# Cross-attention block with rotary positions and a ternary-weight feed-forward network

A Trainium2 kernel in raw Bass, and a series of changes to it. Each change is traced through the code, then its result is given.

The kernel runs in stages: `project` normalises the rows and builds split query and key parts, `attend` computes softmax attention, `ternarise` prepares the feed-forward weights, and `mix` and `ffn` finish the block. Within a stage each engine that takes part has its own program, and in the stages other than `ternarise` `run_steps` gives most of them some unrolled steps, a loop of `TURN = 4` steps per turn and an unrolled tail. A step handles several tiles at different ages through `at.back(...)`, and buffers are reused by `at.slot(...)`. Within a stage engines are ordered by semaphores, most of whose counts grow with the tile number. Query and key parts pass through DRAM: the sync engine stores them from `parts` in `project` and loads them again in `attend`.

## The inputs

The reference program's inputs, by name, type and shape:

~~~text
x: float32 [4, 512, 512]
ctx_1024: float32 [4, 512, 256]
fside_BxSx2_0: float32 [4, 512, 2]
L0_xattn_Wq: float32 [512, 512]
L0_xattn_Wkv: float32 [256, 1024]
L0_xattn_Wout: float32 [512, 512]
L0_xattn_bout: float32 [512]
L0_ffn_w_fc: float32 [2048, 512]
L0_ffn_w_proj: float32 [512, 2048]
~~~

## The kernel

This version passes the check below. Parts that the changes do not touch are left out, as marked.

~~~python
import math
from contextlib import ExitStack
import concourse.bass as bass
from concourse import mybir
F32 = mybir.dt.float32
BF16 = mybir.dt.bfloat16
F16 = mybir.dt.float16
ACT = mybir.ActivationFunctionType
ALU = mybir.AluOpType
AX = mybir.AxisListType
P = 128
BATCH, SEQ, DIM, CTX = 4, 512, 512, 256
HEADS, HEAD = 32, 16
FFN = 4 * DIM
ROWS = BATCH * SEQ
TILES = ROWS // P
CHUNKS = SEQ // P
KX, KC = DIM // P, CTX // P
KF = FFN // P
GH = 4
HG = HEADS // GH
GROUPS = BATCH * HG
GW = GH * HEAD
PARTS = 3
STACK = 6 * HEAD
AXES, FREQS = 2, 4
ANGLES = AXES * FREQS
LN_EPS, FFN_EPS = 1e-5, 1e-6
Q_B = 128.0
ROUNDER = 1.5 * 2.0 ** 23
TWO_PI_HIGH = 6.28125
TWO_PI_LOW = 2 * math.pi - TWO_PI_HIGH
PI_BELOW = 3.1415925
TURN = 4
class At:
# ... lines 36 to 40 left out
    def back(self, by):
        return At(self.turn, self.k - by)
    def within(self, count):
        return self.looped or 0 <= self.k < count
# ... lines 45 to 47 left out
    def slot(self, m):
        return self.k % m
def run_steps(eng, count, later, head, step):
    for s in range(head):
        step(At(0, s))
    turns = (count - head) // TURN
    with eng.Fori(0, turns) as turn:
        for u in range(TURN):
            step(At(turn, head + u))
    for s in range(head + turns * TURN, count + later):
        step(At(0, s))
def need(eng, semaphore, value):
    if not isinstance(value, int) or value > 0:
        eng.wait_ge(semaphore, value)
def need_apart(eng, semaphore, value, over):
    if not isinstance(value, int) or value > 0:
        eng.wait_ge(semaphore, value).then_inc(over, 1)
def allocators(nc, stack, stage):
    def sb(name, shape, dt):
        return stack.enter_context(nc.sbuf_tensor(f"{stage}_{name}", shape, dt))
    def pb(name, shape, dt):
        return stack.enter_context(nc.psum_tensor(f"{stage}_{name}", shape, dt))
    def sem(name):
        return stack.enter_context(nc.semaphore(f"{stage}_{name}"))
    return sb, pb, sem
def project(nc, x, ctx, pos, wq, wkv, ident, v_all, q_parts, k_parts):
    with ExitStack() as stack:
# ... lines 75 to 110 left out
        tables_step, angles_ready, sines_ready, tables_ready = (
            sem("tables_step"), sem("angles_ready"), sem("sines_ready"), sem("tables_ready"))
        stats_done, stats_ready, power_ready, rstd_ready = (
            sem("stats_done"), sem("stats_ready"), sem("power_ready"), sem("rstd_ready"))
        xn_ready, x_turned, ctx_turned, xT_saved, ctxT_saved = (
            sem("xn_ready"), sem("x_turned"), sem("ctx_turned"), sem("xT_saved"), sem("ctxT_saved"))
# ... lines 117 to 121 left out
        first_done = [sem(f"{s}_first_done") for s in "kq"]
        rest_done = [sem(f"{s}_rest_done") for s in "kq"]
        second_done = [sem(f"{s}_second_done") for s in "kq"]
        third_done = [sem(f"{s}_third_done") for s in "kq"]
        parts_stored = [sem(f"parts_stored_{i}") for i in range(2)]
        PAIR_STORES = 16 * 2 * 2 * PARTS
        waited = sem("waited")
        block = stack.enter_context(nc.Block())
        @block.sync
        def _(sp):
            x_rows = x.rearrange("b (c p) d -> (b c) p d", p=P)
            ctx_rows = ctx.rearrange("b (c p) d -> (b c) p d", p=P)
            wkv_rows = wkv.rearrange("(k p) n -> p k n", p=P)
# ... lines 135 to 146 left out
            def store(at):
                pair = at.slot(4) // 2
                for s, where in ((0, k_parts), (1, q_parts)):
                    view = where.rearrange("(b k g) t e c -> b g t e k c", b=BATCH, k=KX)
                    sp.wait_ge(second_done[s], at.n + 1)
                    sp.wait_ge(third_done[s], at.n + 1)
                    for part in range(PARTS):
                        for g in range(2):
                            sp.dma_start(view[at.quad, g, part, :, :, pair * 2 * P:(pair + 1) * 2 * P],
                                         parts[g * GW:(g + 1) * GW, pair, s, part]).then_inc(parts_stored[pair], 16)
            def step(at):
                if at.within(TILES) and not (isinstance(at.n, int) and at.n == 0):
                    load_ctx(at)
                    load_x(at)
                if at.back(6).within(TILES) and at.back(6).slot(2) == 1:
                    store(at.back(6))
            run_steps(sp, TILES, 6, 8, step)
            for pair in range(2):
                sp.wait_ge(parts_stored[pair], PAIR_STORES * BATCH)
        @block.tensor
        def _(pe):
            def turn_inputs(at):
                r = at.slot(2)
                pe.wait_ge(ctx_loaded[at.slot(TURN)], at.quad * 16 + 16)
                need(pe, ctxT_saved, at.n)
                for k in range(KC):
                    mm = nc.tensor.transpose(ctxT_bank[:, k * P:(k + 1) * P],
                                             ctx_sb[:, at.slot(TURN), k * P:(k + 1) * P], ident[:])
                mm.then_inc(ctx_turned, 1)
                pe.wait_ge(xn_ready, at.n + 1)
                need(pe, xT_saved, at.n)
                for k in range(KX):
                    mm = nc.tensor.transpose(xT_bank[:, k * P:(k + 1) * P], xn[:, r, k * P:(k + 1) * P], ident[:])
                mm.then_inc(x_turned, 1)
# ... lines 181 to 209 left out
                if at.back(3).within(TILES):
                    project_kv(at.back(3))
                if at.back(4).within(TILES):
                    turn_rotated(at.back(4))
                if at.back(3).within(TILES):
                    project_q(at.back(3))
            run_steps(pe, TILES, 4, 4, step)
        @block.vector
        def _(dve):
            def make_tables():
                flat = angle[:].rearrange("p t a f -> p (t a f)")
                done = [0]
                def then(ins, more=1):
# ... lines 223 to 251 left out
            def statistics(at):
                r = at.slot(2)
                dve.wait_ge(x_loaded[at.slot(TURN)], at.quad * 16 + 16)
                dve.bn_stats(stats[:, r], x_sb[:, at.slot(TURN)]).then_inc(stats_done, 1)
                need_apart(dve, stats_done, at.n + 1, waited)
                need_apart(dve, xn_ready, at.n - 1, waited)
                dve.bn_aggr(moments[:, r], stats[:, r]).then_inc(stats_ready, 1)
            def normalise(at):
                r = at.slot(2)
# ... lines 261 to 284 left out
            def part_now(at, s, part):
                half = at.slot(2)
                return parts[:, at.slot(4) // 2, s, part, :, half * P:(half + 1) * P]
# ... lines 288 to 296 left out
                    rope_products(at.back(3), 0)
                if at.back(4).within(TILES):
                    take_first(at.back(4), 0)
                    take_first(at.back(4), 1)
                if at.back(3).within(TILES):
                    rope_products(at.back(3), 1)
            run_steps(dve, TILES, 4, 4, step)
        @block.scalar
        def _(act):
            def part_now(at, s, part):
                half = at.slot(2)
                return parts[:, at.slot(4) // 2, s, part, :, half * P:(half + 1) * P]
            def order_weights():
# ... lines 310 to 323 left out
            def save_v(at):
                need_apart(act, v_projected, at.n + 1, waited)
                out = v_all[:].rearrange("p (b g) c e -> p b c g e", b=BATCH)[:, at.quad, at.slot(CHUNKS)]
                nc.scalar.copy(out, v_bank.rearrange("p (g e) -> p g e", g=HG)).then_inc(v_saved, 1)
            def first_two(at, s):
                pair = at.slot(4) // 2
                need(act, parts_stored[pair], at.quad * PAIR_STORES)
                act.wait_ge(turned[s], at.n + 1)
                nc.scalar.copy(part_now(at, s, 0), turned_bank[s].rearrange("p (k c) -> p k c", k=KX)
                               ).then_inc(first_done[s], 1)
                act.wait_ge(rest_done[s], at.n + 1)
                nc.scalar.copy(part_now(at, s, 1), rest[s][:].rearrange("p (k c) -> p k c", k=KX)
                               ).then_inc(second_done[s], 1)
# ... lines 337 to 346 left out
                if at.back(4).within(TILES):
                    first_two(at.back(4), 0)
                if at.back(3).within(TILES):
                    save_v(at.back(3))
                if at.back(4).within(TILES):
                    first_two(at.back(4), 1)
            run_steps(act, TILES, 4, 4, step)
        @block.gpsimd
        def _(pool):
            def spread(at):
                r = at.slot(2)
                need_apart(pool, stats_ready, at.n + 1, waited)
                need_apart(pool, xn_ready, at.n - 1, waited)
                pool.tensor_scalar(rstd[:, r, 0:1], moments[:, r, 1:2], LN_EPS, None, ALU.add).then_inc(power_ready, 1)
                pool.wait_ge(power_ready, at.n + 2)
                pool.tensor_tensor(rstd[:, r, 1:2], rstd[:, r, 0:1], half_power[:], ALU.pow).then_inc(rstd_ready, 1)
# ... lines 363 to 366 left out
            def last_part(at, s):
                half = at.slot(2)
                now = lambda part: parts[:, at.slot(4) // 2, s, part, :, half * P:(half + 1) * P]
                pool.wait_ge(second_done[s], at.n + 1)
                pool.tensor_tensor(now(2), rest[s][:].rearrange("p (k c) -> p k c", k=KX), now(1),
                                   ALU.subtract).then_inc(third_done[s], 1)
            pool.memset(half_power[:], -0.5).then_inc(power_ready, 1)
            def step(at):
                if at.within(TILES):
                    spread(at)
                if at.back(3).within(TILES):
                    sum_products(at.back(3), 0)
                if at.back(4).within(TILES):
                    last_part(at.back(4), 0)
                    last_part(at.back(4), 1)
                if at.back(3).within(TILES):
                    sum_products(at.back(3), 1)
            run_steps(pool, TILES, 4, 4, step)
def attend(nc, ident16, v_all, q_parts, k_parts, o_all):
    with ExitStack() as stack:
        sb, pb, sem = allocators(nc, stack, "attend")
        q_stack = sb("q_stack", [P, TURN, GH, SEQ], BF16)
        k_stack = sb("k_stack", [P, TURN, GH, SEQ], BF16)
        probs = sb("probs", [P, CHUNKS, GH, SEQ], F32)
        v_ones = sb("v_ones", [P, 2, CHUNKS, GH, 2 * HEAD], F32)
        maxima = sb("maxima", [P, 2, GH * CHUNKS], F32)
        neg_max = sb("neg_max", [P, 2, GH * CHUNKS], F32)
        max_parts = sb("max_parts", [P, 2, 2 * GH * CHUNKS], BF16)
        max_rows = sb("max_rows", [2 * GH * CHUNKS, 2, P], BF16)
        banks = pb("banks", [P, 8, SEQ], F32)
        score_slot = [banks[:, 0:2], banks[:, 2:4]]
        PV_BANK = banks[:, 7]
        ST_BANK = [4 + k % 3 for k in range(15)] + [5]
        ST_BEFORE = [max(j for j in range(k - 16, k) if ST_BANK[j % 16] == ST_BANK[k]) for k in range(16)]
        STACK_LOADS = 16 * 7
        stacks_loaded = [sem(f"stacks_loaded_{i}") for i in range(TURN)]
        max_loaded = [sem(f"max_loaded_{i}") for i in range(TURN)]
        ones_ready, v_staged = sem("ones_ready"), sem("v_staged")
        scores_ready, scores_read = sem("scores_ready"), sem("scores_read")
        neg_ready, high_ready, split_ready = sem("neg_ready"), sem("high_ready"), sem("split_ready")
        st_ready, exp_done = sem("st_ready"), sem("exp_done")
        pv_done, o_saved = sem("pv_done"), sem("o_saved")
        def score_use(at, j):
            first = at.n * 9 - 1 if at.looped or at.n > 0 else 0
            return first + j + (1 if j >= 2 and (at.looped or at.n > 0) else 0)
        def turn_use(at):
            return at.n * 9 + 10 - (2 if not at.looped and at.n == GROUPS - 1 else 0)
        def score_parity(at, j):
            return (9 * at.k - 1 + j + (j >= 2)) % 2 if at.looped or at.n > 0 else j % 2
        def turn_parity(at):
            return (9 * at.k + 10) % 2
        waited = sem("waited")
        block = stack.enter_context(nc.Block())
        @block.sync
        def _(sp):
            def load_stacks(at):
                slot = at.slot(TURN)
                need(sp, st_ready, (at.n - TURN + 1) * 16)
                for stack_sb, where, runs in (
                    (q_stack, q_parts, ((0, 0, 3), (3, 0, 2), (5, 0, 1))),
                    (k_stack, k_parts, ((0, 1, 1), (1, 0, 1), (2, 0, 1), (3, 0, 3))),
                ):
                    src = where[at.n].rearrange("t (d h) c -> (t d) (h c)", h=GH)
                    for to, part, count in runs:
                        sp.dma_start(
                            stack_sb[to * HEAD:(to + count) * HEAD, slot].rearrange("p h c -> p (h c)"),
                            src[part * HEAD:(part + count) * HEAD],
                        ).then_inc(stacks_loaded[slot], 16)
            def load_max(at):
                sp.wait_ge(scores_read, turn_use(at) + 1)
                sp.dma_start(
                    q_stack[STACK:STACK + 2, at.slot(TURN)].rearrange("p h (c q) -> p (h c) q", c=CHUNKS),
                    max_rows[:, at.slot(2)],
                ).then_inc(max_loaded[at.slot(TURN)], 16)
            def step(at):
                if at.within(GROUPS):
                    load_stacks(at)
                if at.back(2).within(GROUPS):
                    load_max(at.back(2))
            run_steps(sp, GROUPS, 3, 4, step)
        @block.tensor
        def _(pe):
            def scores(at, j):
                head, slot = j // 2, at.slot(TURN)
                if j == 0:
                    pe.wait_ge(stacks_loaded[slot], at.quad * STACK_LOADS + STACK_LOADS)
                need(pe, scores_read, score_use(at, j) - 1)
                for i in range(2):
                    c = j % 2 * 2 + i
                    mm = nc.tensor.matmul(score_slot[score_parity(at, j)][:, i],
                                          q_stack[0:STACK, slot, head, c * P:(c + 1) * P],
                                          k_stack[0:STACK, slot, head, :], start=True, stop=True)
                mm.then_inc(scores_ready, 1)
            def turn_max(at):
                pe.wait_ge(split_ready, at.n + 1)
                need(pe, scores_read, turn_use(at) - 1)
                out = score_slot[turn_parity(at)][0:2 * GH * CHUNKS, 0, 0:P // 2].bitcast(BF16)
                nc.tensor.transpose(out, max_parts[:, at.slot(2)], ident16[:]).then_inc(scores_ready, 1)
            def scores_turned(at, k):
                c, head, slot = k // GH, k % GH, at.slot(TURN)
                if k == 0:
                    pe.wait_ge(max_loaded[slot], at.quad * 16 + 16)
                need(pe, exp_done, at.n * 16 + ST_BEFORE[k] + 1)
                nc.tensor.matmul(banks[:, ST_BANK[k]], k_stack[0:STACK + 2, slot, head, c * P:(c + 1) * P],
                                 q_stack[0:STACK + 2, slot, head, :], start=True, stop=True).then_inc(st_ready, 1)
            def weigh_v(at, c):
# ... lines 473 to 476 left out
                for j in range(GH):
                    mm = nc.tensor.matmul(PV_BANK[32 * j:32 * j + 32], v_ones[:, at.slot(2), c, j, :],
                                          probs[:, c, j, :], start=(c == 0), stop=(c == CHUNKS - 1))
                mm.then_inc(pv_done, 1)
            pe.wait_ge(ones_ready, 2)
            def step(at):
# ... lines 483 to 502 left out
        def _(dve):
            def row_maxima(at, j):
                dve.wait_ge(scores_ready, score_use(at, j) + 1)
                if j == 0:
                    need(dve, split_ready, at.n - 1)
                dve.tensor_reduce(maxima[:, at.slot(2), 2 * j:2 * j + 2], score_slot[score_parity(at, j)],
                                  AX.X, ALU.max).then_inc(scores_read, 1)
            def save_turned(at):
                dve.wait_ge(scores_ready, turn_use(at) + 1)
                last = at.back(2)
                if last.looped or last.n >= 0:
                    dve.wait_ge(max_loaded[last.slot(TURN)], last.quad * 16 + 16)
                dve.tensor_copy(max_rows[:, at.slot(2)],
                                score_slot[turn_parity(at)][0:2 * GH * CHUNKS, 0, 0:P // 2].bitcast(BF16)
                                ).then_inc(scores_read, 1)
            dve.memset(v_ones[:], 1.0).then_inc(ones_ready, 1)
            dve.memset(k_stack[STACK:STACK + 2], 1.0).then_inc(ones_ready, 1)
            def step(at):
                for j in range(2 * GH):
                    if j == 2 and at.back(1).within(GROUPS):
                        save_turned(at.back(1))
                    if at.within(GROUPS):
                        row_maxima(at, j)
            run_steps(dve, GROUPS, 2, 4, step)
        @block.scalar
        def _(act):
            def exponentials(at, k):
                c, head = k // GH, k % GH
                act.wait_ge(st_ready, at.n * 16 + k + 1)
                if head == 0:
                    need(act, pv_done, (at.n - 1) * CHUNKS + c + 1)
                nc.scalar.activation(probs[:, c, head, :], banks[:, ST_BANK[k]], ACT.Exp,
                                     scale=1 / math.sqrt(HEAD)).then_inc(exp_done, 1)
            def save_sums(at):
                need_apart(act, pv_done, (at.n + 1) * CHUNKS, waited)
                nc.scalar.copy(o_all[:, at.n], PV_BANK).then_inc(o_saved, 1)
            def step(at):
                for k in range(16):
                    if at.back(2).within(GROUPS):
                        exponentials(at.back(2), k)
                    if k == 3 and at.back(3).within(GROUPS):
                        save_sums(at.back(3))
            run_steps(act, GROUPS, 3, 4, step)
        @block.gpsimd
        def _(pool):
            def stage_v(at):
                need(pool, pv_done, (at.n - 1) * CHUNKS)
                pool.tensor_copy(v_ones[:, at.slot(2), :, :, 0:HEAD],
                                 v_all[:, at.n].rearrange("p c (h d) -> p c h d", h=GH)).then_inc(v_staged, 1)
            def split_maxima(at):
                r, half = at.slot(2), GH * CHUNKS
                need_apart(pool, scores_read, score_use(at, 7) + 1, waited)
                pool.tensor_scalar(neg_max[:, r], maxima[:, r], -1.0, None, ALU.mult).then_inc(neg_ready, 1)
                need_apart(pool, neg_ready, at.n + 1, waited)
                if at.looped or at.n >= 2:
                    need_apart(pool, scores_ready, turn_use(at.back(2)) + 1, waited)
                pool.tensor_scalar(max_parts[:, r, 0:half], neg_max[:, r], 1.0, None, ALU.mult
                                   ).then_inc(high_ready, 1)
                pool.wait_ge(high_ready, at.n + 1)
                pool.tensor_tensor(max_parts[:, r, half:2 * half], neg_max[:, r], max_parts[:, r, 0:half],
                                   ALU.subtract).then_inc(split_ready, 1)
            pool.wait_ge(ones_ready, 1)
            def step(at):
                if at.back(2).within(GROUPS):
                    stage_v(at.back(2))
                if at.within(GROUPS):
                    split_maxima(at)
            run_steps(pool, GROUPS, 2, 4, step)
def ternarise(nc, w_fc, w_proj, ident16, fcT, projT, gammas):
    with ExitStack() as stack:
        sb, pb, sem = allocators(nc, stack, "ternarise")
        WIDTH = FFN * DIM // P
# ... lines 575 to 582 left out
        loaded = [sem(f"raw_loaded_{w}") for w in ("fc", "proj")]
        ones_ready, summed, total_ready = sem("ones_ready"), sem("summed"), sem("total_ready")
        gamma_ready, limits_ready, cut, ternary_ready = (
            sem("gamma_ready"), sem("limits_ready"), sem("cut"), sem("ternary_ready"))
        turned, saved = sem("turned"), sem("saved")
        PIECES = WIDTH // FFN
        waited = sem("waited")
        block = stack.enter_context(nc.Block())
        @block.sync
        def _(sp):
            sp.dma_start(raw[0][:].rearrange("p (o d) -> p o d", d=DIM),
                         w_fc.rearrange("(o p) d -> p o d", p=P)).then_inc(loaded[0], 16)
            sp.dma_start(raw[1][:].rearrange("p (o d) -> p o d", d=FFN),
                         w_proj.rearrange("(o p) d -> p o d", p=P)).then_inc(loaded[1], 16)
# ... lines 597 to 624 left out
        def _(pe):
            pe.wait_ge(ones_ready, 1)
            for w in range(2):
                pe.wait_ge(summed, w + 1)
                nc.tensor.matmul(banks[:, w, 0:1], ones[:], sums[:, w:w + 1], start=True, stop=True
                                 ).then_inc(total_ready, 1)
            for n in range(2 * PIECES * 2):
                pe.wait_ge(ternary_ready, n // 2 + 1)
                need(pe, saved, n - 1)
                out = banks[:, 2 + n % 2].bitcast(F16)
                w, first = n // (2 * PIECES), n % (2 * PIECES) * 8
                for i in range(8):
                    mm = nc.tensor.transpose(out[:, i * P:(i + 1) * P],
                                             ternary[w][:, (first + i) * P:(first + i + 1) * P], ident16[:])
                mm.then_inc(turned, 1)
        @block.scalar
        def _(act):
            for n in range(4 * PIECES):
                act.wait_ge(turned, n + 1)
                src = banks[:, 2 + n % 2].bitcast(F16)
                m = n % (2 * PIECES)
                if n < 2 * PIECES:
                    out = fcT[:].rearrange("p k (o q) -> p o k q", q=P)[:, 2 * m:2 * m + 2]
                    src = src.rearrange("p (o k q) -> p o k q", o=2, k=KX)
                    for o in range(2):
                        ins = nc.scalar.copy(out[:, o], src[:, o])
                else:
                    out = projT[:, m % 2 * 8:m % 2 * 8 + 8, m // 2 * P:(m // 2 + 1) * P]
                    ins = nc.scalar.copy(out, src.rearrange("p (k q) -> p k q", k=8))
                ins.then_inc(saved, 1)
            act.wait_ge(saved, 4 * PIECES)
def mix(nc, x, wout, bout, ident, ident16, o_all, gammas, x1, uT, row_scale):
    with ExitStack() as stack:
# ... lines 658 to 685 left out
        quant_step, u_step, u_ready, u_turned, uT_saved = (
            sem("quant_step"), sem("u_step"), sem("u_ready"), sem("u_turned"), sem("uT_saved"))
        waited = sem("waited")
        block = stack.enter_context(nc.Block())
        @block.sync
        def _(sp):
            x_rows = x.rearrange("b (c p) d -> (b c) p d", p=P)
            sp.dma_start(bout_sb[:], bout.rearrange("(a d) -> a d", a=1).to_broadcast([P, DIM])
                         ).then_inc(bout_loaded, 16)
            def load(at):
                need(sp, x_bias_ready, at.n - TURN + 1)
                sp.dma_start(x_in[:, at.slot(TURN)], x_rows[at.n]).then_inc(x_in_loaded[at.slot(TURN)], 16)
                need(sp, rows_ready, at.n - 1)
                c = at.slot(CHUNKS)
                sp.dma_start(o_in[:, at.slot(2)],
                             o_all[:].rearrange("p (b g) q -> p b g q", b=BATCH)[:, at.quad, :, c * P:(c + 1) * P]
                             ).then_inc(o_in_loaded[at.slot(2)], 16)
            load(At(0, 0))
            sp.dma_start(wout_sb[:], wout.rearrange("(k p) n -> p k n", p=P)).then_inc(wout_loaded, 16)
            for s in range(1, TURN):
                load(At(0, s))
            run_steps(sp, TILES - TURN, 0, 0, lambda at: load(at.back(-TURN)))
        @block.tensor
        def _(pe):
# ... lines 710 to 743 left out
                if at.back(1).within(TILES):
                    turn_attn(at.back(1))
                if at.back(4).within(TILES):
                    turn_u(at.back(4))
                if at.back(2).within(TILES):
                    project_out(at.back(2))
            run_steps(pe, TILES, 4, 4, step)
        @block.vector
        def _(dve):
            def divide(at):
                rows = rows_bank.rearrange("p a (m e) -> p (a m) e", e=2 * HEAD)
                dve.wait_ge(rows_ready, at.n + 1)
                dve.reciprocal(inverse[:], rows[:, :, HEAD]).then_inc(inverse_ready, 1)
# ... lines 757 to 761 left out
            def add_residual(at):
                dve.wait_ge(y_ready, at.n + 1)
                dve.wait_ge(x_bias_ready, at.n + 1)
                dve.tensor_tensor(x1[:, at.n], y_bank, x_bias[:, at.slot(2)], ALU.add).then_inc(x1_ready, 1)
                need_apart(dve, x1_ready, at.n + 1, waited)
                dve.bn_stats(stats[:], x1[:, at.n]).then_inc(stats_done, 1)
                need_apart(dve, stats_done, at.n + 1, waited)
                need_apart(dve, scale_ready, at.n - 1, waited)
                dve.bn_aggr(moments[:, at.slot(2)], stats[:]).then_inc(stats_ready, 1)
            def quantise(at):
                r, steps = at.slot(2), at.n * 5
                dve.wait_ge(stats_ready, at.n + 1)
                dve.tensor_scalar(centred[:], x1[:, at.n], moments[:, r, 0:1], None, ALU.subtract
                                  ).then_inc(quant_step, 1)
                dve.wait_ge(quant_step, steps + 1)
                dve.tensor_reduce(absmax[:, 0:1], centred[:], AX.X, ALU.max, apply_absolute_value=True
                                  ).then_inc(quant_step, 1)
                dve.wait_ge(quant_step, steps + 2)
                dve.reciprocal(absmax[:, 1:2], absmax[:, 0:1]).then_inc(quant_step, 1)
                dve.wait_ge(quant_step, steps + 3)
                dve.tensor_scalar(absmax[:, 2:3], absmax[:, 1:2], Q_B, None, ALU.mult).then_inc(quant_step, 1)
                dve.wait_ge(spread_ready, at.n + 1)
                dve.scalar_tensor_tensor(absmax[:, 3:4], absmax[:, 1:2], 0.0, powers[:, r, 5:6], ALU.mult, ALU.add
                                         ).then_inc(quant_step, 1)
                dve.wait_ge(quant_step, steps + 5)
                dve.tensor_scalar(u[:], centred[:], absmax[:, 2:3], Q_B, ALU.mult, ALU.min).then_inc(u_step, 1)
                dve.scalar_tensor_tensor(row_scale[:, at.n], absmax[:, 0:1], absmax[:, 3:4], gamma_128[:],
                                         ALU.mult, ALU.mult).then_inc(scale_ready, 1)
                need(dve, u_turned, at.n - 1)
                dve.wait_ge(u_step, at.n * 2 + 1)
                dve.tensor_scalar(u_parts[:, r, 0], u[:], -Q_B, None, ALU.max).then_inc(u_step, 1)
                dve.wait_ge(u_step, at.n * 2 + 2)
                dve.scalar_tensor_tensor(u_parts[:, r, 1], u[:], -Q_B, u_parts[:, r, 0], ALU.max, ALU.subtract
                                         ).then_inc(u_ready, 1)
            dve.tensor_scalar(gamma_128[:], gammas[:, 0:1], 1 / Q_B, None, ALU.mult)
            def step(at):
                if at.back(3).within(TILES):
                    quantise(at.back(3))
                if at.within(TILES):
                    divide(at)
                if at.back(2).within(TILES):
                    add_residual(at.back(2))
            run_steps(dve, TILES, 3, 4, step)
        @block.scalar
        def _(act):
            def save_attn(at):
                act.wait_ge(attn_turned, at.n + 1)
                need(act, y_ready, at.n - 1)
                nc.scalar.copy(attnT[:, at.slot(2)], attnT_bank).then_inc(attnT_saved, 1)
            def save_u(at):
                need_apart(act, u_turned, at.n + 1, waited)
                nc.scalar.copy(uT[:, at.n], uT_bank).then_inc(uT_saved, 1)
            def step(at):
                if at.back(1).within(TILES):
                    save_attn(at.back(1))
                if at.back(4).within(TILES):
                    save_u(at.back(4))
            run_steps(act, TILES, 4, 4, step)
        @block.gpsimd
        def _(pool):
            def add_bias(at):
                pool.wait_ge(x_in_loaded[at.slot(TURN)], at.quad * 16 + 16)
                need(pool, x1_ready, at.n - 1)
                pool.tensor_tensor(x_bias[:, at.slot(2)], x_in[:, at.slot(TURN)], bout_sb[:], ALU.add
                                   ).then_inc(x_bias_ready, 1)
            def spread(at):
                r = at.slot(2)
                now = lambda i: powers[:, r, i:i + 1]
                count = [0]
                def then(ins):
                    count[0] += 1
                    ins.then_inc(spread_step, 1)
                    need_apart(pool, spread_step, at.n * 6 + count[0], waited)
                need_apart(pool, stats_ready, at.n + 1, waited)
                need_apart(pool, scale_ready, at.n - 1, waited)
                then(pool.tensor_scalar(now(0), moments[:, r, 1:2], LN_EPS, None, ALU.add))
                then(pool.tensor_tensor(now(1), now(0), half_power[:], ALU.pow))
                then(pool.tensor_tensor(now(2), now(1), now(1), ALU.mult))
                then(pool.tensor_tensor(now(3), now(2), moments[:, r, 1:2], ALU.mult))
                then(pool.tensor_scalar(now(3), now(3), FFN_EPS, None, ALU.add))
                then(pool.tensor_tensor(now(4), now(3), half_power[:], ALU.pow))
                pool.tensor_tensor(now(5), now(4), now(1), ALU.mult).then_inc(spread_ready, 1)
            pool.memset(half_power[:], -0.5).then_inc(power_set, 1)
            pool.wait_ge(power_set, 1)
            pool.wait_ge(bout_loaded, 16)
            def step(at):
                if at.within(TILES):
                    add_bias(at)
                if at.back(2).within(TILES):
                    spread(at.back(2))
            run_steps(pool, TILES, 2, 4, step)
def ffn(nc, ident16, o_all, uT, row_scale, gammas, x1, fcT, projT, out):
    with ExitStack() as stack:
        sb, pb, sem = allocators(nc, stack, "ffn")
        spare = o_all[:].rearrange("p g q -> p (g q)")
        h = spare[:, 0:2 * FFN].rearrange("p (s c) -> p s c", s=2)
        h_parts = spare[:, 2 * FFN:4 * FFN].bitcast(F16).rearrange("p (s t c) -> p s t c", s=2, t=2)
# ... lines 859 to 867 left out
        banks = pb("banks", [P, 8, DIM], F32)
        fc_ready, h_ready = sem("fc_ready"), sem("h_ready")
        stats_done, stats_ready, eps_added, spread_ready, power_set = (
            sem("stats_done"), sem("stats_ready"), sem("eps_added"), sem("spread_ready"), sem("power_set"))
        quant_step, gamma_set, parts_ready, scale_ready = (
            sem("quant_step"), sem("gamma_set"), sem("parts_ready"), sem("scale_ready"))
        h_turned, hT_saved, proj_ready, y_ready = sem("h_turned"), sem("hT_saved"), sem("proj_ready"), sem("y_ready")
        out_stored = [sem(f"out_stored_{i}") for i in range(2)]
        QUARTERS = FFN // DIM
        waited = sem("waited")
        block = stack.enter_context(nc.Block())
        @block.sync
        def _(sp):
            out_rows = out.rearrange("b (c p) d -> (b c) p d", p=P)
            def store(at):
                sp.wait_ge(y_ready, at.n + 1)
                sp.dma_start(out_rows[at.n], y[:, at.slot(2)]).then_inc(out_stored[at.slot(2)], 16)
            run_steps(sp, TILES, 0, 4, store)
            for i in range(2):
                sp.wait_ge(out_stored[i], 16 * TILES // 2)
        @block.tensor
        def _(pe):
            def expand(at, o):
                need(pe, h_ready, (at.n - 1) * QUARTERS + o + 1)
                for k in range(KX):
                    for part in range(2):
                        mm = nc.tensor.matmul(banks[:, o], uT[:, at.n, (part * KX + k) * P:(part * KX + k + 1) * P],
                                              fcT[:, k, o * DIM:(o + 1) * DIM],
                                              start=(k + part == 0), stop=(k == KX - 1 and part == 1))
                mm.then_inc(fc_ready, 1)
            def turn_h(at, j):
                if j == 0:
                    pe.wait_ge(parts_ready, at.n + 1)
                need(pe, hT_saved, at.n * 4 + j - 1)
                for i in range(8):
# ... lines 903 to 920 left out
                        turn_h(before, 2 * half + 1)
                    if at.within(TILES):
                        expand(at, 2 * half)
                        expand(at, 2 * half + 1)
                if before.within(TILES):
                    contract(before)
            run_steps(pe, TILES, 2, 4, step)
        @block.scalar
        def _(act):
            def activate(at, o):
                need_apart(act, fc_ready, at.n * QUARTERS + o + 1, waited)
                if o == 0:
                    need_apart(act, parts_ready, at.n - 1, waited)
                nc.scalar.activation(h[:, at.slot(2), o * DIM:(o + 1) * DIM], banks[:, o], ACT.Gelu,
                                     scale=row_scale[:, at.n]).then_inc(h_ready, 1)
            def save_turned(at, j):
                act.wait_ge(h_turned, at.n * 4 + j + 1)
                need(act, proj_ready, at.n - 1)
                nc.scalar.copy(hT[:, at.slot(2), j].rearrange("p k r -> p (k r)"),
                               banks[:, 4 + j % 2].bitcast(F16)).then_inc(hT_saved, 1)
            def step(at):
                before = at.back(2)
                for half in range(2):
                    if before.within(TILES):
                        save_turned(before, 2 * half)
                        save_turned(before, 2 * half + 1)
                    if at.within(TILES):
                        activate(at, 2 * half)
                        activate(at, 2 * half + 1)
            run_steps(act, TILES, 2, 4, step)
        @block.vector
        def _(dve):
            def statistics(at):
                r = at.slot(2)
                for o in range(QUARTERS):
                    dve.wait_ge(h_ready, at.n * QUARTERS + o + 1)
                    dve.bn_stats(stats[:, o], h[:, r, o * DIM:(o + 1) * DIM]).then_inc(stats_done, 1)
                need_apart(dve, stats_done, at.n * QUARTERS + QUARTERS, waited)
                dve.bn_aggr(moments[:, r], stats[:].rearrange("p o s -> p (o s)")).then_inc(stats_ready, 1)
            def quantise(at):
                r, steps = at.slot(2), at.n * 7
                now = h[:, r, :]
                dve.wait_ge(stats_ready, at.n + 1)
                dve.tensor_scalar(now, now, moments[:, r, 0:1], None, ALU.subtract).then_inc(quant_step, 1)
                dve.wait_ge(quant_step, steps + 1)
                dve.tensor_reduce(absmax[:, 0:1], now, AX.X, ALU.max, apply_absolute_value=True
                                  ).then_inc(quant_step, 1)
                dve.wait_ge(quant_step, steps + 2)
                dve.reciprocal(absmax[:, 1:2], absmax[:, 0:1]).then_inc(quant_step, 1)
                dve.wait_ge(quant_step, steps + 3)
                dve.tensor_scalar(absmax[:, 2:3], absmax[:, 1:2], Q_B, None, ALU.mult).then_inc(quant_step, 1)
                dve.wait_ge(spread_ready, at.n + 1)
                dve.scalar_tensor_tensor(absmax[:, 3:4], absmax[:, 1:2], 0.0, powers[:, r, 1:2], ALU.mult, ALU.add
                                         ).then_inc(quant_step, 1)
                dve.wait_ge(quant_step, steps + 5)
                dve.tensor_scalar(now, now, absmax[:, 2:3], Q_B, ALU.mult, ALU.min).then_inc(quant_step, 1)
                dve.scalar_tensor_tensor(out_scale[:, at.slot(TURN)], absmax[:, 0:1], absmax[:, 3:4], gamma_128[:],
                                         ALU.mult, ALU.mult).then_inc(scale_ready, 1)
                need(dve, h_turned, (at.n - 1) * 4)
                dve.wait_ge(quant_step, steps + 6)
                dve.tensor_scalar(h_parts[:, r, 0], now, -Q_B, None, ALU.max).then_inc(quant_step, 1)
                dve.wait_ge(quant_step, steps + 7)
                dve.scalar_tensor_tensor(h_parts[:, r, 1], now, -Q_B, h_parts[:, r, 0], ALU.max, ALU.subtract
                                         ).then_inc(parts_ready, 1)
            def finish(at):
                r = at.slot(2)
                dve.wait_ge(proj_ready, at.n + 1)
                dve.wait_ge(scale_ready, at.n + 1)
                before = at.back(2)
                if before.looped or before.n >= 0:
# ... lines 991 to 995 left out
            def step(at):
                if at.back(3).within(TILES):
                    finish(at.back(3))
                if at.back(1).within(TILES):
                    statistics(at.back(1))
                    quantise(at.back(1))
            run_steps(dve, TILES, 3, 4, step)
        @block.gpsimd
        def _(pool):
            def spread(at):
                r = at.slot(2)
                need_apart(pool, stats_ready, at.n + 1, waited)
                need_apart(pool, scale_ready, at.n - 1, waited)
                pool.tensor_scalar(powers[:, r, 0:1], moments[:, r, 1:2], FFN_EPS, None, ALU.add
                                   ).then_inc(eps_added, 1)
                pool.wait_ge(eps_added, at.n + 1)
                pool.tensor_tensor(powers[:, r, 1:2], powers[:, r, 0:1], half_power[:], ALU.pow
                                   ).then_inc(spread_ready, 1)
            pool.memset(half_power[:], -0.5).then_inc(power_set, 1)
            pool.wait_ge(power_set, 1)
            run_steps(pool, TILES, 0, 4, spread)
def xattn_ffn(nc, x, ctx, pos, wq, wkv, wout, bout, w_fc, w_proj, out):
    q_parts = nc.dram_tensor("q_parts", [GROUPS, PARTS, GW, SEQ], BF16).ap()
    k_parts = nc.dram_tensor("k_parts", [GROUPS, PARTS, GW, SEQ], BF16).ap()
    with ExitStack() as stack:
# ... lines 1021 to 1027 left out
            def _(pool):
                for n, square in enumerate((ident, identh, identb)):
                    pool.memset(square[:], 0.0).then_inc(filled, 1)
                    pool.wait_ge(filled, 2 * n + 1)
                    pool.affine_select(out=square[:], in_=square[:], compare_op=ALU.not_equal, fill=1.0, base=0,
                                       pattern=[[-1, P]], channel_multiplier=1).then_inc(filled, 1)
        with ExitStack() as attention:
            sb2, _, _ = allocators(nc, attention, "kept")
            o_all = sb2("o_all", [P, GROUPS, SEQ], F32)
            with nc.sbuf_tensor("v_all", [P, GROUPS, CHUNKS, GW], F32) as v_all:
# ... lines 1038 to 1048 left out
_INS = ["x", "ctx_1024", "fside_BxSx2_0", "L0_xattn_Wq", "L0_xattn_Wkv", "L0_xattn_Wout", "L0_xattn_bout",
        "L0_ffn_w_fc", "L0_ffn_w_proj"]
_OUTS = [((BATCH, SEQ, DIM), "float32")]
def kernel(**inputs):
# ... lines 1053 to 1058 left out
    for name in _INS:
        a = _np.ascontiguousarray(inputs[name])
        arrays[f"in_{name}_dram"] = a
        args.append(nc.dram_tensor(f"in_{name}_dram", a.shape, _mybir.dt.from_np(a.dtype), kind="ExternalInput").ap())
    for i, (shape, dtype) in enumerate(_OUTS):
        dt = _mybir.dt.from_np(_np.dtype(dtype))
        args.append(nc.dram_tensor(f"out_{i}_dram", shape, dt, kind="ExternalOutput").ap())
# ... lines 1066 to 1070 left out
~~~

## The check

Each version is built for the chip and then run in the instruction-level simulator with its race detector on. The run must end, and the outputs must be finite and agree with the reference within bounds. A version can fail by a data race (a PSUM bank conflict among them), a semaphore race, a deadlock, NaN or inf, wrong values, a read of memory that it has not written, or a refusal by the build. The simulator fills memory that was never written with NaN and refuses most reads of bytes that still belong to an earlier tile.

## Change 1, to the kernel above

~~~diff
--- before.py
+++ after.py
@@ -125,6 +125,7 @@
         third_done = [sem(f"{s}_third_done") for s in "kq"]
         parts_stored = [sem(f"parts_stored_{i}") for i in range(2)]
         PAIR_STORES = 16 * 2 * 2 * PARTS
+        START = 1
         waited = sem("waited")
         block = stack.enter_context(nc.Block())
         @block.sync
@@ -162,7 +163,7 @@
                     store(at.back(6))
             run_steps(sp, TILES, 6, 8, step)
             for pair in range(2):
-                sp.wait_ge(parts_stored[pair], PAIR_STORES * BATCH)
+                sp.wait_ge(parts_stored[pair], PAIR_STORES * BATCH + START)
         @block.tensor
         def _(pe):
             def turn_inputs(at):
~~~

The change defines `START = 1` in `project` and adds it to the value of `parts_stored[pair]` for which the sync engine waits after its last step. Two things are to be checked: whether the increments of `parts_stored[pair]` add up to `PAIR_STORES * BATCH + START`, and whether the wait in `first_two` on `at.quad * PAIR_STORES` still matches what `store` has added by then.

`store` issues, for each of two values of `s`, three parts and two halves `g`: 12 DMAs, each with `.then_inc(parts_stored[pair], 16)`, which is 192 = `PAIR_STORES`. It runs for tiles with `slot(2) == 1`, so tiles 1, 5, 9 and 13 feed pair 0 and tiles 3, 7, 11 and 15 feed pair 1. Four stores per pair give 768. `START = 1` appears only in its definition and in the final wait; no printed line adds it to the semaphore. The total stays 768 while the wait asks for 769.

In `first_two` the wait is still `at.quad * PAIR_STORES`, at most 3 * 192 = 576. Earlier quads' stores supply exactly that, so the scalar engine goes on and every store is issued.

The sync engine then reaches `sp.wait_ge(parts_stored[pair], PAIR_STORES * BATCH + START)` for pair 0 with nothing left to raise it. It never gets to `load_stacks` in `attend`, so the tensor engine's `stacks_loaded` could never rise either. The program cannot end: a deadlock.

Verdict: it deadlocks.

Result: the version deadlocked.

~~~text
DeadlockException: Deadlock detected!
simulate(): machine quiescent with 5 timeline(s) still parked — deadlock:
  The program has branches, so an instruction said to be still to come may never run.
  Core 0: SP is stuck at I-332 (EventSemaphore, just after kernel.py:156): project_parts_stored_0 (Sem145) is 768 and must be >= 769. Everything found on this core that adds to it has run; SP I-314 (DMACopy, kernel.py:156) is the last in program order.
  Core 0: ACT is stuck at I-1333 (EventSemaphore, just before kernel.py:535): barrier_Pool_Activation_PE_DVE_SP_release (Sem97) is 0 and must be >= 1. PL I-1342 (EventSemaphore, just before kernel.py:556) would add 4, but comes 1 instruction after I-1341, where PL is stuck; 4 more instructions would add to it.
[cut]
~~~

## Change 2, to the kernel above

~~~diff
--- before.py
+++ after.py
@@ -770,7 +770,6 @@
                 dve.bn_aggr(moments[:, at.slot(2)], stats[:]).then_inc(stats_ready, 1)
             def quantise(at):
                 r, steps = at.slot(2), at.n * 5
-                dve.wait_ge(stats_ready, at.n + 1)
                 dve.tensor_scalar(centred[:], x1[:, at.n], moments[:, r, 0:1], None, ALU.subtract
                                   ).then_inc(quant_step, 1)
                 dve.wait_ge(quant_step, steps + 1)
~~~

The change removes the vector engine's wait on `stats_ready` at the start of `quantise` in `mix`. Two things are to be checked: whether the `x1` tile that `quantise` reads is already written under the earlier wait on `x1_ready`, and whether the `bn_aggr` write of `moments` has completed before the first `tensor_scalar` reads `moments[:, r, 0:1]`.

In `add_residual` the `tensor_tensor` that writes `x1[:, at.n]` carries `.then_inc(x1_ready, 1)`, and `need_apart(dve, x1_ready, at.n + 1, waited)` follows on the same engine before `bn_stats`. `quantise` for that tile comes later in the same program, so its read of `x1` is covered.

`step` calls `quantise(at.back(3))` first and `add_residual(at.back(2))` last. Tile n's `bn_aggr` therefore ends step n + 2, and step n + 3 opens with `quantise` of the same tile. With the wait gone, the vector instruction right after `bn_aggr` into `moments[:, r]` is the `tensor_scalar` that takes `moments[:, r, 0:1]` as its scalar. `bn_aggr` raises `stats_ready`, yet the vector engine does not wait on it; its `spread_ready` wait comes only after this read.

Sharing an engine does not help: the Trainium skill's page "VectorE: DVE Perf Modes" reports a `[P,1]` statistic used by the very next instruction as read stale. The subtraction races with the write of the mean, starting at tile 0.

Verdict: it fails with a data race.

Result: the version failed with a data race.

~~~text
RaceCondition: Single-core race (core 0)
READ(mix_moments) without proper synchronization with prior op WRITE(mix_moments) which is DVE instruction #520, but this READ is only synchronized with DVE instructions through #519.
Prior Instruction I-4065 : DVE BNStatsAggregate out=[dt.float32@mix_moments_set:[[4, 128], [1, 2]]] in=[dt.float32@mix_stats_set:[[6, 128], [1, 6]]]  update:S[mix_stats_ready]++1
Current Instruction I-4066 : DVE TensorScalarPtr out=[dt.float32@mix_centred_set:[[512, 128], [1, 512]]] in=[dt.float32@kept_x1_set:[[8192, 128], [1, 512]], dt.float32@mix_moments_set:[[4, 128], [1, 1]]] op0=AluOpType.subtract reverse0=False op1=AluOpType.bypass reverse1=False apply_transpose=False is_tensor_scalar_addr=False is_scalar_tensor_tensor=False is_tensor_tensor_scan=False negate_second_output=False  update:S[mix_quant_step]++1
~~~

## Change 3, to the kernel above

~~~diff
--- before.py
+++ after.py
@@ -125,6 +125,7 @@
         third_done = [sem(f"{s}_third_done") for s in "kq"]
         parts_stored = [sem(f"parts_stored_{i}") for i in range(2)]
         PAIR_STORES = 16 * 2 * 2 * PARTS
+        START = 1
         waited = sem("waited")
         block = stack.enter_context(nc.Block())
         @block.sync
@@ -162,7 +163,7 @@
                     store(at.back(6))
             run_steps(sp, TILES, 6, 8, step)
             for pair in range(2):
-                sp.wait_ge(parts_stored[pair], PAIR_STORES * BATCH)
+                sp.wait_ge(parts_stored[pair], PAIR_STORES * BATCH + START)
         @block.tensor
         def _(pe):
             def turn_inputs(at):
@@ -213,7 +214,7 @@
                     turn_rotated(at.back(4))
                 if at.back(3).within(TILES):
                     project_q(at.back(3))
-            run_steps(pe, TILES, 4, 4, step)
+            run_steps(pe, TILES, 4, 5, step)
         @block.vector
         def _(dve):
             def make_tables():
@@ -300,7 +301,7 @@
                     take_first(at.back(4), 1)
                 if at.back(3).within(TILES):
                     rope_products(at.back(3), 1)
-            run_steps(dve, TILES, 4, 4, step)
+            run_steps(dve, TILES, 4, 5, step)
         @block.scalar
         def _(act):
             def part_now(at, s, part):
@@ -327,7 +328,7 @@
                 nc.scalar.copy(out, v_bank.rearrange("p (g e) -> p g e", g=HG)).then_inc(v_saved, 1)
             def first_two(at, s):
                 pair = at.slot(4) // 2
-                need(act, parts_stored[pair], at.quad * PAIR_STORES)
+                need(act, parts_stored[pair], at.quad * PAIR_STORES + START)
                 act.wait_ge(turned[s], at.n + 1)
                 nc.scalar.copy(part_now(at, s, 0), turned_bank[s].rearrange("p (k c) -> p k c", k=KX)
                                ).then_inc(first_done[s], 1)
@@ -371,6 +372,8 @@
                 pool.tensor_tensor(now(2), rest[s][:].rearrange("p (k c) -> p k c", k=KX), now(1),
                                    ALU.subtract).then_inc(third_done[s], 1)
             pool.memset(half_power[:], -0.5).then_inc(power_ready, 1)
+            for pair in range(2):
+                pool.sem_inc(parts_stored[pair], START)
             def step(at):
                 if at.within(TILES):
                     spread(at)
@@ -381,7 +384,7 @@
                     last_part(at.back(4), 1)
                 if at.back(3).within(TILES):
                     sum_products(at.back(3), 1)
-            run_steps(pool, TILES, 4, 4, step)
+            run_steps(pool, TILES, 4, 5, step)
 def attend(nc, ident16, v_all, q_parts, k_parts, o_all):
     with ExitStack() as stack:
         sb, pb, sem = allocators(nc, stack, "attend")
@@ -747,7 +750,7 @@
                     turn_u(at.back(4))
                 if at.back(2).within(TILES):
                     project_out(at.back(2))
-            run_steps(pe, TILES, 4, 4, step)
+            run_steps(pe, TILES, 4, 5, step)
         @block.vector
         def _(dve):
             def divide(at):
@@ -801,7 +804,7 @@
                     divide(at)
                 if at.back(2).within(TILES):
                     add_residual(at.back(2))
-            run_steps(dve, TILES, 3, 4, step)
+            run_steps(dve, TILES, 3, 5, step)
         @block.scalar
         def _(act):
             def save_attn(at):
@@ -816,7 +819,7 @@
                     save_attn(at.back(1))
                 if at.back(4).within(TILES):
                     save_u(at.back(4))
-            run_steps(act, TILES, 4, 4, step)
+            run_steps(act, TILES, 4, 5, step)
         @block.gpsimd
         def _(pool):
             def add_bias(at):
@@ -849,7 +852,7 @@
                     add_bias(at)
                 if at.back(2).within(TILES):
                     spread(at.back(2))
-            run_steps(pool, TILES, 2, 4, step)
+            run_steps(pool, TILES, 2, 5, step)
 def ffn(nc, ident16, o_all, uT, row_scale, gammas, x1, fcT, projT, out):
     with ExitStack() as stack:
         sb, pb, sem = allocators(nc, stack, "ffn")
@@ -924,7 +927,7 @@
                         expand(at, 2 * half + 1)
                 if before.within(TILES):
                     contract(before)
-            run_steps(pe, TILES, 2, 4, step)
+            run_steps(pe, TILES, 2, 5, step)
         @block.scalar
         def _(act):
             def activate(at, o):
@@ -947,7 +950,7 @@
                     if at.within(TILES):
                         activate(at, 2 * half)
                         activate(at, 2 * half + 1)
-            run_steps(act, TILES, 2, 4, step)
+            run_steps(act, TILES, 2, 5, step)
         @block.vector
         def _(dve):
             def statistics(at):
@@ -999,7 +1002,7 @@
                 if at.back(1).within(TILES):
                     statistics(at.back(1))
                     quantise(at.back(1))
-            run_steps(dve, TILES, 3, 4, step)
+            run_steps(dve, TILES, 3, 5, step)
         @block.gpsimd
         def _(pool):
             def spread(at):
~~~

The change has the pool engine raise each `parts_stored[pair]` by `START`, adds `START` to both waits on it, and lengthens most heads in `project`, `mix` and `ffn` to 5. Two things are to be checked: whether the wait in `first_two` passes only after the pair's earlier stores have finished, and whether loops beginning at step 5 keep every tile's slots and thresholds.

`pool.sem_inc(parts_stored[pair], START)` runs once per pair before the pool's steps and adds 1. A `store` adds 12 * 16 = 192, and it needs `third_done`, which the pool raises later, so the 1 is always in first. At quad q, `first_two` asks for 192q + 1. The pair's next store needs `second_done` from this quad, which follows the quad's first wait on the pair, so until that wait passes DMAs can have added at most 192q. Reaching 192q + 1 there thus requires all earlier stores to be complete, and the quad's later waits on the pair come after it on the same engine. Quad 0 asks for 1, which the pool gives without waiting; the final wait of 769 equals 4 * 192 + 1.

A head of 5 makes (16 - 5) // 4 = 2 turns: steps 0 to 4, then 5 to 12, then a tail from 13 to 15 + `later`. Each step number still occurs once, in order. Looped `k` is 5 to 8, and turns add four, so `k % m` for m = 2 or 4 still matches the tile. `at.back(4)` starts at tile 1, inside the range. Counts depend on tile numbers, so engines with heads of 4 and 5 agree.

Verdict: it passes the check.

Result: the version passed the check.

## Change 4, on top of change 3

~~~diff
--- before.py
+++ after.py
@@ -301,7 +301,7 @@
                     take_first(at.back(4), 1)
                 if at.back(3).within(TILES):
                     rope_products(at.back(3), 1)
-            run_steps(dve, TILES, 4, 5, step)
+            run_steps(dve, TILES, 4, 4, step)
         @block.scalar
         def _(act):
             def part_now(at, s, part):
@@ -328,7 +328,7 @@
                 nc.scalar.copy(out, v_bank.rearrange("p (g e) -> p g e", g=HG)).then_inc(v_saved, 1)
             def first_two(at, s):
                 pair = at.slot(4) // 2
-                need(act, parts_stored[pair], at.quad * PAIR_STORES + START)
+                need(act, parts_stored[pair], at.quad * PAIR_STORES)
                 act.wait_ge(turned[s], at.n + 1)
                 nc.scalar.copy(part_now(at, s, 0), turned_bank[s].rearrange("p (k c) -> p k c", k=KX)
                                ).then_inc(first_done[s], 1)
@@ -351,7 +351,7 @@
                     save_v(at.back(3))
                 if at.back(4).within(TILES):
                     first_two(at.back(4), 1)
-            run_steps(act, TILES, 4, 4, step)
+            run_steps(act, TILES, 4, 5, step)
         @block.gpsimd
         def _(pool):
             def spread(at):
~~~

In `project` the change sets the vector engine's head to 4 and the scalar engine's to 5, and drops `START` from the wait in `first_two`. Two things are to be checked: whether the scalar steps keep their `pair` and `quad` when the loop begins at step 5, and whether `parts_stored[pair]` reaching `at.quad * PAIR_STORES` implies that all earlier stores from `parts` have finished.

The scalar engine now unrolls steps 0 to 4, loops over 5 to 12 and finishes with 13 to 19. `first_two(at.back(4), ...)` gets tile 0 unrolled, then `k` = 1 to 4 in each turn. `at.slot(4) // 2` gives pairs 0, 1, 1, 0, which fit tiles 1 to 4 and, four later, 5 to 8. Tile 4 is the first of quad 1. These indices hold, as does the vector engine's head of 4 with three turns.

`pool.sem_inc(parts_stored[pair], START)` still puts 1 into each semaphore before any store, since `store` waits for the pool's `third_done`. The twelve DMAs of pair 0 in the first batch carry the count from 1 to 193. Tile 4 now waits for 1 * 192 only, so 191 DMA increments suffice: one is still missing.

The Trainium skill's page "DMA: Bandwidth & Descriptors" says each DMA engine that takes part posts its own +1 and only the full 16 means all data has landed. One of the twelve may be unfinished, so the copy into `part_now(at, s, 0)` may start before all the earlier stores from `parts` have finished. The wait is a semaphore race.

Verdict: it fails with a semaphore race.

Result: the version failed with a semaphore race.

~~~text
SemaphoreRace: Activation (I-1262) waits for semaphore $145 project_parts_stored_0 >= 192, which can be met part-way through SP (I-112) (incremented it to 17), SP (I-113) (incremented it to 33), SP (I-114) (incremented it to 49), SP (I-115) (incremented it to 65), SP (I-116) (incremented it to 81), SP (I-117) (incremented it to 97), SP (I-120) (incremented it to 113), SP (I-121) (incremented it to 129), SP (I-122) (incremented it to 145), SP (I-123) (incremented it to 161), SP (I-124) (incremented it to 177), SP (I-125) (incremented it to 193): on hardware the wait may pass before all of it has landed.
~~~

## Change 5, on top of change 3

~~~diff
--- before.py
+++ after.py
@@ -351,7 +351,7 @@
                     save_v(at.back(3))
                 if at.back(4).within(TILES):
                     first_two(at.back(4), 1)
-            run_steps(act, TILES, 4, 4, step)
+            run_steps(act, TILES, 4, 5, step)
         @block.gpsimd
         def _(pool):
             def spread(at):
~~~

The change raises the head of the scalar engine's `run_steps` in `project` from 4 to 5, so its loop begins one step later. Two things are to be checked: whether `first_two` waits for the right `parts_stored[pair]` count, `START` included, in each unrolled and looped step, and whether every tile still passes once through `save_v` and `first_two` with the slots the other engines use.

In `first_two` the wait asks for `at.quad * PAIR_STORES + START`, that is 192q + 1. The pool adds `START = 1` before its steps, and each `store` adds 12 * 16 = 192 to its pair. Tile 0 falls in unrolled step 4 and asks for 1. The loop, steps 5 to 12, gives tiles 1 to 8: tiles 1 to 3 ask for 1, tiles 4 to 7 for 193 and tile 8 for 385. The tail gives tiles 9 to 11 for 385 and 12 to 15 for 577. A quad's own store of a pair needs `second_done`, raised after the quad's first wait on that pair, so that wait requires exactly the earlier stores to be complete, and the quad's later waits on the pair follow it on the same engine.

`run_steps` still calls steps 0 to 19 once each. `save_v(at.back(3))` takes tiles 0 and 1 unrolled, 2 to 9 looped and 10 to 15 in the tail, where `within(TILES)` drops tile 16. `first_two` ends with tile 15 at step 19. Since turns add four, `k % 2` and `k % 4` equal the tile's own residues, so `half`, `pair` and the `v_all` chunk match the other engines.

Verdict: it passes the check.

Result: the version passed the check.

## Change 6, on top of change 5

~~~diff
--- before.py
+++ after.py
@@ -852,7 +852,7 @@
                     add_bias(at)
                 if at.back(2).within(TILES):
                     spread(at.back(2))
-            run_steps(pool, TILES, 2, 5, step)
+            run_steps(pool, TILES, 2, 4, step)
 def ffn(nc, ident16, o_all, uT, row_scale, gammas, x1, fcT, projT, out):
     with ExitStack() as stack:
         sb, pb, sem = allocators(nc, stack, "ffn")
@@ -927,7 +927,7 @@
                         expand(at, 2 * half + 1)
                 if before.within(TILES):
                     contract(before)
-            run_steps(pe, TILES, 2, 5, step)
+            run_steps(pe, TILES, 2, 4, step)
         @block.scalar
         def _(act):
             def activate(at, o):
~~~

The change sets the head of the pool engine's `run_steps` in `mix` and of the tensor engine's in `ffn` from 5 back to 4. Two things are to be checked: whether `add_bias` and `spread` keep their slots and their `x_in_loaded` and `spread_step` thresholds, and whether `expand`, `turn_h` and `contract` still handle each tile once, in step with engines whose loops begin at step 5.

With head 4 the pool in `mix` has three turns: steps 0 to 3, then 4 to 15, then 16 and 17. `add_bias` sees looped `k` = 4 to 7, so its slots are 0 to 3. The sync engine adds 16 to each `x_in_loaded` slot once per four tiles, matching `at.quad * 16 + 16`. `spread(at.back(2))` sees `k` = 2 to 5, and `r` is `k % 2`. Its six `then` calls add six to `spread_step` per tile, so `at.n * 6 + count[0]` is the exact running total; the seventh operation raises `spread_ready` instead.

The tensor engine in `ffn` likewise calls steps 0 to 17 once each, in order. `expand` covers tiles 0 to 3 unrolled and 4 to 15 looped, and `within(TILES)` bars it from steps 16 and 17. It raises `fc_ready` four times per tile, and `activate` waits for `at.n * QUARTERS + o + 1`. `turn_h` waits for `parts_ready` at n + 1, also by tile number. The scalar and vector loops beginning at step 5 visit the same tiles in the same order, and the semaphores count tiles, not turns, so the handshakes stay aligned.

Verdict: it passes the check.

Result: the version passed the check.
